# A change to a kernel

A Trainium2 kernel in Tile. Each change is traced through the code before it is run; then its result is given, and at the end why.

## The inputs

The reference program's inputs, by name, type and shape:

~~~text
L0_attn_u: float32 [8, 512, 256]
L0_attn_in_proj_w: float32 [1552, 256]
L0_attn_conv_w: float32 [1024, 1, 4]
L0_attn_conv_b: float32 [1024]
L0_attn_dt_bias: float32 [8]
L0_attn_A_log: float32 [8]
L0_attn_D: float32 [8]
L0_attn_fc_D_w: float32 [8, 512]
L0_attn_norm_w: float32 [512]
L0_attn_out_proj_w: float32 [256, 512]
L0_ffn_Wr: float32 [256, 8]
L0_ffn_br: float32 [8]
L0_ffn_W1: float32 [8, 256, 1024]
L0_ffn_b1: float32 [8, 1024]
L0_ffn_W2: float32 [8, 1024, 256]
L0_ffn_b2: float32 [8, 256]
L1_attn_Wq: float32 [256, 256]
L1_attn_Wk: float32 [256, 256]
L1_attn_Wv: float32 [256, 256]
L1_attn_Wo: float32 [256, 256]
L1_attn_W_down_kv: float32 [256, 64]
L1_attn_W_up_k: float32 [64, 256]
L1_attn_W_up_v: float32 [64, 256]
L1_ffn_router_w: float32 [8, 256]
L1_ffn_router_b: float32 [8]
L1_ffn_experts_inter: float32 [7, 256, 1024]
L1_ffn_experts_out: float32 [7, 1024, 256]
~~~

## The kernel

This version passes the check below. Parts that the changes do not touch are left out, as marked.

~~~python
from contextlib import ExitStack
import concourse.bass as bass
import concourse.tile as tile
from concourse import mybir
from concourse._compat import with_exitstack
from concourse.masks import make_identity
FP = mybir.dt.float32
I32 = mybir.dt.int32
AF = mybir.ActivationFunctionType
ALU = mybir.AluOpType
AX = mybir.AxisListType
PSUM = bass.MemoryType.PSUM
DRAM = bass.MemoryType.DRAM
P = 128
B, S, DM = 8, 512, 256
NT = B * S
NTILE = NT // P
TPB = S // P
KC = DM // P
EPS = 1e-5
DI, NH, HD, DS = 512, 8, 64, 128
HC = DI // P
NXBC = 8
NE, FF = 8, 1024
FC = FF // P
NBLK = (NT + NE * (P - 1)) // P
CAP = NT // NE
NE1 = NE - 1
NSLOT1 = NE1 * CAP
HALF = CAP // 2
AH, AD, DL = 16, 16, 64
VW = AH * (AD + 1) + 16
CLAMP = 10000.0
DECAY = 0.01 * 0.01
def bc(ap, axis, shape):
    return ap.unsqueeze(axis).to_broadcast(shape)
@with_exitstack
def tile_kernel(ctx: ExitStack, tc: tile.TileContext, t, out: bass.AP):
    nc = tc.nc
    V, A, G, T, Y = nc.vector, nc.scalar, nc.gpsimd, nc.tensor, nc.sync
    const = ctx.enter_context(tc.tile_pool(name="const", bufs=1))
    res = ctx.enter_context(tc.tile_pool(name="res", bufs=1))
    dram = ctx.enter_context(tc.tile_pool(name="dram", bufs=1, space=DRAM))
    def ctile(name, shape, dtype=FP, pool=None):
        return (pool or const).tile(shape, dtype, name=name, tag=name)
    def load(name, shape, pool=None):
        w = ctile("w_" + name, shape, pool=pool)
        Y.dma_start(out=w, in_=t[name])
        return w
    ident = ctile("ident", [P, P])
    make_identity(nc, ident)
    ones = ctile("ones", [P, P])
    G.memset(ones, 1.0)
    def triangle(name, op, cm, step):
        m = ctile(name, [P, P])
        G.affine_select(out=m, in_=ones, pattern=[[step, P]], compare_op=op, fill=0.0, base=0, channel_multiplier=cm)
        return m
# ... lines 58 to 62 left out
    G.iota(pidx, pattern=[[0, 1]], base=0, channel_multiplier=1, allow_small_or_imprecise_dtypes=True)
    iota_e = ctile("iota_e", [P, NE])
    G.iota(iota_e, pattern=[[1, NE]], base=-NE, channel_multiplier=0, allow_small_or_imprecise_dtypes=True)
    iota_t = ctile("iota_t", [P, NTILE])
    G.iota(iota_t, pattern=[[P, NTILE]], base=0, channel_multiplier=0, allow_small_or_imprecise_dtypes=True)
    iota_b = ctile("iota_b", [P, NBLK])
    G.iota(iota_b, pattern=[[1, NBLK]], base=0, channel_multiplier=0, allow_small_or_imprecise_dtypes=True)
    zero = ctile("zero", [P, DM])
    G.memset(zero, 0.0)
    x_sb = res.tile([P, NTILE, DM], FP, name="x_sb", tag="x_sb")
    xnT = res.tile([P, KC, NT], FP, name="xnT", tag="xnT")
    xd0 = dram.tile([NBLK * P, DM], FP, name="xd0", tag="xd0")
    yd0 = dram.tile([NBLK * P, DM], FP, name="yd0", tag="yd0")
    xd1 = dram.tile([NSLOT1, DM], FP, name="xd1", tag="xd1")
    yd1 = dram.tile([NSLOT1 + 1, DM], FP, name="yd1", tag="yd1")
    for b in range(B):
# ... lines 79 to 81 left out
        )
    def clear(dst, rows):
        n = rows // P
        A.dma_start(out=dst.rearrange("(p r) d -> p r d", p=P), in_=bc(zero, 1, [P, n, DM]))
    clear(xd0, NBLK * P)
    clear(xd1, NSLOT1)
    A.dma_start(out=yd1[NSLOT1 : NSLOT1 + 1, :], in_=zero[0:1, :])
    def norm_and_project(xn, w_proj, n_proj, proj, pool, psum):
        for b in range(B):
            mv = pool.tile([P, TPB, 2], FP, name="mv", tag="mv")
            for c in range(TPB):
                st = pool.tile([P, 6], FP, name="st", tag="st", bufs=4)
                V.bn_stats(st, x_sb[:, b * TPB + c, :])
                V.bn_aggr(mv[:, c, :], st)
            ve = pool.tile([P, TPB], FP, name="ve", tag="ve")
# ... lines 97 to 103 left out
            for k in range(KC):
                tp = psum.tile([P, S], FP, name="tp", tag="tp", bufs=3)
# ... lines 106 to 108 left out
            pp = psum.tile([P, TPB, n_proj], FP, name="pp", tag="pp", bufs=2)
# ... lines 110 to 116 left out
    def rsqrt(pool, v, shape):
        sq = pool.tile(shape, FP, name="rq_s", tag="rq_s")
        A.activation(sq, v, AF.Sqrt)
        r = pool.tile(shape, FP, name="rq_r", tag="rq_r")
        V.reciprocal(r, sq)
        h = pool.tile(shape, FP, name="rq_h", tag="rq_h")
        V.tensor_tensor(h, r, r, ALU.mult)
        V.tensor_tensor(h, h, v, ALU.mult)
        V.tensor_scalar(h, h, -0.5, 1.5, ALU.mult, ALU.add)
        V.tensor_tensor(r, r, h, ALU.mult)
        return r
    E3 = [P, NTILE, NE]
    def softmax_experts(pool, logits, bias):
        pr = pool.tile(E3, FP, name="pr", tag="pr")
        V.tensor_tensor(pr, logits, bc(bias, 1, E3), ALU.add)
        m = pool.tile([P, NTILE], FP, name="sm_m", tag="sm_m")
        V.tensor_reduce(m, pr, AX.X, ALU.max)
        V.tensor_tensor(pr, pr, bc(m, 2, E3), ALU.subtract)
        A.activation(pr, pr, AF.Exp)
        V.tensor_reduce(m, pr, AX.X, ALU.add)
        V.reciprocal(m, m)
        V.tensor_tensor(pr, pr, bc(m, 2, E3), ALU.mult)
        return pr
    def first_max(pool, pr, tag):
        m = pool.tile([P, NTILE], FP, name="fm_m" + tag, tag="fm_m" + tag)
        V.tensor_reduce(m, pr, AX.X, ALU.max)
        oh = pool.tile(E3, FP, name="fm_o" + tag, tag="fm_o" + tag)
        V.tensor_tensor(oh, pr, bc(m, 2, E3), ALU.is_equal)
        V.tensor_tensor(oh, oh, bc(iota_e, 1, E3), ALU.mult)
        i = pool.tile([P, NTILE], FP, name="fm_i" + tag, tag="fm_i" + tag)
        V.tensor_reduce(i, oh, AX.X, ALU.min)
        V.tensor_tensor(oh, bc(i, 2, E3), bc(iota_e, 1, E3), ALU.is_equal)
        return m, oh
    def ranks(pool, psum, mask):
        flat = mask.rearrange("p t e -> p (t e)")
        pre = psum.tile([P, NTILE * NE], FP, name="pre", tag="pp", bufs=2)
        T.matmul(pre, row_lt, flat, start=True, stop=True)
        tot = psum.tile([P, NTILE * NE], FP, name="tot", tag="pp", bufs=2)
        T.matmul(tot, ones, flat, start=True, stop=True)
        total = pool.tile(E3, FP, name="rk_t", tag="rk_t")
# ... lines 157 to 159 left out
        while sh < NTILE:
            nxt = pool.tile(E3, FP, name="rk_c", tag="rk_c", bufs=2)
# ... lines 162 to 165 left out
        rank = pool.tile(E3, FP, name="rk_r", tag="rk_r")
        V.tensor_tensor(rank, cum, total, ALU.subtract)
        V.tensor_tensor(rank, rank, pre.rearrange("p (t e) -> p t e", e=NE), ALU.add)
        n = pool.tile([P, NE], FP, name="rk_n", tag="rk_n")
        V.tensor_copy(n, cum[:, NTILE - 1, :])
        return rank, n
    def slots_of(pool, oh, where, tag):
        pick = pool.tile(E3, FP, name="so_p", tag="so_p")
        V.tensor_tensor(pick, oh, where, ALU.mult)
        s = pool.tile([P, NTILE], FP, name="so_s" + tag, tag="so_s" + tag)
        V.tensor_reduce(s, pick, AX.X, ALU.add)
        return s
    l0 = ctx.enter_context(ExitStack())
    l0c = l0.enter_context(tc.tile_pool(name="l0c", bufs=1))
# ... lines 180 to 194 left out
    sel = l0c.tile([NH, HC, P], FP, name="sel", tag="sel")
# ... lines 196 to 204 left out
    dt = l0c.tile(D3, FP, name="dt", tag="dt")
    da = l0c.tile(D3, FP, name="da", tag="da")
    gate = l0c.tile([P, NTILE], FP, name="gate", tag="gate")
    slot0 = l0c.tile([P, NTILE], I32, name="slot0", tag="slot0")
    w_idx = l0c.tile([P, NBLK], I32, name="w_idx", tag="w_idx")
    blk_oh = l0c.tile([NE, NBLK], FP, name="blk_oh", tag="blk_oh")
    xs = ctx.enter_context(ExitStack())
    xn = xs.enter_context(tc.tile_pool(name="x0", bufs=1, side="right")).tile(
        [P, NTILE, DM], FP, name="xn0", tag="xn0"
    )
    with tc.tile_pool(name="r0", bufs=2) as pool, tc.tile_pool(name="r0b", bufs=1) as big, tc.tile_pool(
        name="r0p", bufs=2, space=PSUM
    ) as psum:
        proj = big.tile([P, NTILE, 2 * NH + NE], FP, name="proj0", tag="proj0")
# ... lines 219 to 223 left out
        over = big.tile([P, NE, NTILE], FP, name="over", tag="over")
        V.tensor_tensor(over, bc(n, 2, [P, NE, NTILE]), bc(iota_t, 1, [P, NE, NTILE]), ALU.is_gt)
        nb = big.tile([P, NE], FP, name="nb", tag="nb")
        V.tensor_reduce(nb, over, AX.X, ALU.add)
        end = big.tile([P, NE], FP, name="end", tag="end")
# ... lines 229 to 231 left out
        first = big.tile([P, NE], FP, name="first", tag="first")
# ... lines 233 to 237 left out
        past = big.tile(B3, FP, name="past", tag="past")
        V.tensor_tensor(past, bc(end[:, : NE - 1], 1, B3), bc(iota_b, 2, B3), ALU.is_le)
        be = big.tile([P, NBLK], FP, name="be", tag="be")
# ... lines 241 to 249 left out
        v = big.tile(D3, FP, name="sp_v", tag="sp_v")
        V.tensor_tensor(v, proj[:, :, : 2 * NH], bc(dt_bias, 1, D3), ALU.add)
        u = big.tile(D3, FP, name="sp_u", tag="sp_u")
        A.activation(u, v, AF.Abs)
        A.activation(u, u, AF.Exp, scale=-1.0)
        z = big.tile(D3, FP, name="sp_z", tag="sp_z")
# ... lines 256 to 258 left out
        z2 = big.tile(D3, FP, name="sp_z2", tag="sp_z2")
# ... lines 260 to 269 left out
        ea = big.tile([P, 2 * NH], FP, name="ea", tag="ea")
# ... lines 271 to 273 left out
    with tc.tile_pool(name="m1", bufs=1) as p1, tc.tile_pool(name="m2", bufs=2) as p2, tc.tile_pool(
        name="mp", bufs=1, space=PSUM
    ) as psum, ExitStack() as es:
        def bank(name, shape):
            return psum.tile(shape, FP, name=name, tag="bank", bufs=4)
        def banks(name, shape):
            return psum.tile(shape, FP, name=name, tag="banks", bufs=2)
        def expert_block(j):
            xd = e2.tile([P, DM], FP, name="xd", tag="xd")
            Y.dma_start(out=xd, in_=xd0[j * P : (j + 1) * P, :])
            gat = dict(in_offset=bass.IndirectOffsetOnAxis(ap=w_idx[:, j : j + 1], axis=0), out_offset=None)
            w1 = e2.tile([P, KC * FF], FP, name="w1", tag="w1")
            G.indirect_dma_start(out=w1, in_=t["w1"], bounds_check=NE * P - 1, oob_is_err=False, **gat)
            w2 = e1.tile([P, FC * DM], FP, name="w2", tag="w2")
            G.indirect_dma_start(out=w2, in_=t["w2"], bounds_check=NE * P - 1, oob_is_err=False, **gat)
            b1 = e2.tile([P, FC], FP, name="b1", tag="b1")
            G.indirect_dma_start(out=b1, in_=t["b1"], bounds_check=NE * P - 1, oob_is_err=False, **gat)
            ohb = e2.tile([NE, P], FP, name="ohb", tag="ohb")
# ... lines 292 to 295 left out
            xdT = e2.tile([P, DM], FP, name="xdT", tag="xdT")
            A.copy(xdT, tp)
            hp = banks("h_ps", [P, FC, P])
            hT = e1.tile([P, FC, P], FP, name="hT", tag="hT")
# ... lines 300 to 314 left out
            yo = e2.tile([P, DM], FP, name="yo", tag="yo")
            A.copy(yo, yp)
            Y.dma_start(out=yd0[j * P : (j + 1) * P, :], in_=yo)
        def scan_chunk(c, d, b, xc, x_tok, b_tok, st, yT, step):
# ... lines 319 to 325 left out
            HP = [P, NH, HD]
            au = p1.tile(H3, FP, name="au", tag="au")
# ... lines 328 to 334 left out
            mt = p2.tile(H3, FP, name="mt", tag="mt")
# ... lines 336 to 338 left out
            cbm = p2.tile([P, P], FP, name="cbm", tag="cbm")
            V.tensor_tensor(cbm, cb, msk, ALU.mult)
            V.tensor_tensor(mt, mt, bc(cbm, 1, H3), ALU.mult)
            xdt = p2.tile([P, DI], FP, name="xdt", tag="xdt")
# ... lines 343 to 357 left out
            if not first:
                ar = p1.tile([P, NH, HD], FP, name="ar", tag="ar")
# ... lines 360 to 366 left out
                ex = p2.tile([P, HC, P], FP, name="ex", tag="ex")
# ... lines 368 to 373 left out
            if not last:
# ... lines 375 to 377 left out
                dec = p2.tile([P, 2, NH], FP, name="dec", tag="dec")
                A.activation(dec, dp, AF.Exp)
                xdd = p1.tile([P, DI], FP, name="xdd", tag="xdd")
# ... lines 381 to 392 left out
        def state_space(b):
            toks = slice(b * S, (b + 1) * S)
            zs = p1.tile([P, HC, S], FP, name="zs", tag="zs")
            xc = p1.tile([P, NXBC, S], FP, name="xc", tag="xc")
            for o in range(HC + NXBC):
# ... lines 398 to 406 left out
                cv = p2.tile([P, S], FP, name="cv", tag="cv")
# ... lines 408 to 413 left out
            x_tok = p1.tile([P, TPB, DI], FP, name="x_tok", tag="x_tok")
            b_tok = p1.tile([P, TPB, 2, P], FP, name="b_tok", tag="b_tok")
# ... lines 416 to 425 left out
            yT = p1.tile([P, HC, S], FP, name="yT", tag="yT")
# ... lines 427 to 429 left out
            fd = p1.tile([NH, S], FP, name="fd", tag="fd")
# ... lines 431 to 439 left out
            st = [p1.tile([P, DI], FP, name=f"st{d}", tag=f"st{d}") for d in range(2)]
# ... lines 441 to 452 left out
            ms = p2.tile([P, TPB], FP, name="ms", tag="ms")
# ... lines 454 to 461 left out
        done = 0
        for b in range(B):
            state_space(b)
            if b == 0:
                xs.close()
                e1 = es.enter_context(tc.tile_pool(name="e1", bufs=1, side="right"))
                e2 = es.enter_context(tc.tile_pool(name="e2", bufs=2, side="right"))
# ... lines 469 to 474 left out
            for i in range(NTILE - TPB if b == B - 1 else 0, NTILE if b == B - 1 else NTILE - TPB):
                yg = e2.tile([P, DM], FP, name="yg", tag="xd")
# ... lines 477 to 484 left out
    l1c = ctx.enter_context(tc.tile_pool(name="l1c", bufs=1))
    w_r = load("w_r", [P, KC, NE], l1c)
    rb = load("rb", [P, NE], l1c)
# ... lines 488 to 493 left out
    Y.dma_start(out=hv[:DL, :, :AD], in_=t["w_uv"])
    G.memset(hv[DL : DL + 1, :, AD : AD + 1], 1.0)
    NBAND = 2 * S - P
    band = l1c.tile([P, NBAND], FP, name="band", tag="band")
    G.iota(band, pattern=[[1, NBAND]], base=P - S, channel_multiplier=-1, allow_small_or_imprecise_dtypes=True)
    A.activation(band, band, AF.Abs)
    A.activation(band, band, AF.Exp, scale=-DECAY)
    slot1 = [l1c.tile([P, NTILE], I32, name=f"slot1{k}", tag=f"slot1{k}") for k in range(2)]
    wsel = [l1c.tile([P, NTILE], FP, name=f"wsel{k}", tag=f"wsel{k}") for k in range(2)]
    xn = xs.enter_context(tc.tile_pool(name="x1", bufs=1, side="right")).tile(
        [P, NTILE, DM], FP, name="xn1", tag="xn1"
    )
    with tc.tile_pool(name="r1", bufs=2) as pool, tc.tile_pool(name="r1b", bufs=1) as big, tc.tile_pool(
        name="r1p", bufs=2, space=PSUM
    ) as psum:
        proj = big.tile([P, NTILE, NE], FP, name="proj1", tag="proj1")
# ... lines 510 to 512 left out
        rest = big.tile(E3, FP, name="rest", tag="rest")
# ... lines 514 to 516 left out
        mask = big.tile(E3, FP, name="mask", tag="mask")
        for m, oh in ((m1, oh1), (m2, oh2)):
            pos = big.tile([P, NTILE], FP, name="pos", tag="pos")
# ... lines 520 to 522 left out
        rank, _ = ranks(big, psum, mask)
        noop = big.tile([P, NTILE], FP, name="noop", tag="noop")
        V.tensor_tensor(noop, pr[:, :, NE1], mask[:, :, NE1], ALU.mult)
        valid = big.tile(E3, FP, name="valid", tag="valid")
        V.tensor_scalar(valid, rank, float(CAP), None, ALU.is_lt)
        G.memset(valid[:, :, NE1 : NE1 + 1], 0.0)
        base = big.tile([P, NE], FP, name="base", tag="base")
        V.tensor_scalar(base, iota_e, float(CAP), float(NE * CAP - NSLOT1), ALU.mult, ALU.add)
        V.tensor_tensor(rank, rank, bc(base, 1, E3), ALU.add)
        for k, (m, oh) in enumerate(((m1, oh1), (m2, oh2))):
            V.tensor_tensor(oh, oh, valid, ALU.mult)
            sl = slots_of(big, oh, rank, "k")
            V.tensor_scalar(sl, sl, float(NSLOT1), None, ALU.add)
            V.tensor_copy(slot1[k], sl)
            V.tensor_copy(wsel[k], slots_of(big, oh, pr, "w"))
        for i in range(NTILE):
            xi = x_sb[:, i, :]
            V.scalar_tensor_tensor(xi, xn[:, i, :], noop[:, i : i + 1], xi, ALU.mult, ALU.add)
            for k in range(2):
                G.indirect_dma_start(
                    out=xd1, out_offset=bass.IndirectOffsetOnAxis(ap=slot1[k][:, i : i + 1], axis=0),
                    in_=xn[:, i, :], in_offset=None, bounds_check=NSLOT1 - 1, oob_is_err=False,
                )
    with tc.tile_pool(name="a1", bufs=1) as p1, tc.tile_pool(name="a2", bufs=2) as p2, tc.tile_pool(
        name="ap", bufs=1, space=PSUM
    ) as psum, ExitStack() as es:
        def bank(name, shape):
            return psum.tile(shape, FP, name=name, tag="bank", bufs=1)
        w_kv = p1.tile([P, KC, DL], FP, name="w_kv", tag="w_kv")
        w_kt = p2.tile([P, KC, DM], FP, name="w_kt", tag="qT", bufs=6)
        Y.dma_start(out=w_kt, in_=t["w_kt"])
        w_vt = p2.tile([P, KC, DM], FP, name="w_vt", tag="kT", bufs=6)
        Y.dma_start(out=w_vt, in_=t["w_vt"])
        w_dn = p1.tile([P, KC, DL], FP, name="w_dn", tag="w_dn")
        Y.dma_start(out=w_dn, in_=t["w_dn"])
        V.tensor_tensor(w_kt, w_kt, w_vt, ALU.add)
        for k in range(KC):
            wp = bank("wp", [P, DL])
            for o in range(KC):
                T.matmul(wp, w_kt[:, o, k * P : (k + 1) * P], w_dn[:, o, :], start=(o == 0), stop=(o == KC - 1))
            V.tensor_copy(w_kv[:, k, :], wp)
        def expert(e):
            w1 = e1.tile([P, KC, FF], FP, name="e_w1", tag="e_w1")
            Y.dma_start(out=w1, in_=t["ei"][e])
            w2 = e1.tile([P, FC, DM], FP, name="e_w2", tag="e_w2")
            Y.dma_start(out=w2, in_=t["eo"][e])
            for half in range(2):
                at = slice(e * CAP + half * HALF, e * CAP + (half + 1) * HALF)
                xd = e2.tile([P, 2, DM], FP, name="e_xd", tag="e_rows")
                Y.dma_start(out=xd, in_=xd1[at, :].rearrange("(c p) d -> p c d", p=P))
                xdT = e1.tile([P, KC, HALF], FP, name="e_xdT", tag="e_xdT")
                tp = bank("e_tp", [P, KC, HALF])
                for k in range(KC):
                    for c in range(2):
                        T.transpose(tp[:, k, c * P : (c + 1) * P], xd[:, c, k * P : (k + 1) * P], ident)
                A.copy(xdT, tp)
                yield
                hT = e1.tile([P, FC, HALF], FP, name="e_hT", tag="e_hT")
                for f in range(FC):
                    hp = bank("e_hp", [P, HALF])
                    for k in range(KC):
                        T.matmul(hp, w1[:, k, f * P : (f + 1) * P], xdT[:, k, :], start=(k == 0), stop=(k == KC - 1))
                    A.activation(hT[:, f, :], hp, AF.Relu)
                    yield
                yo = e2.tile([P, 2, DM], FP, name="e_yo", tag="e_rows")
                for c in range(2):
                    yp = bank("e_yp", [P, DM])
                    for f in range(FC):
                        T.matmul(yp, hT[:, f, c * P : (c + 1) * P], w2[:, f, :], start=(f == 0), stop=(f == FC - 1))
                        if f % 2 == 1 and f < FC - 1:
                            yield
                    A.copy(yo[:, c, :], yp)
                    yield
                Y.dma_start(out=yd1[at, :].rearrange("(c p) d -> p c d", p=P), in_=yo)
        def project(b, got):
            toks = slice(b * S, (b + 1) * S)
            lp = bank("lp", [DL, S])
            for k in range(KC):
                T.matmul(lp, w_kv[:, k, :], xnT[:, k, toks], start=(k == 0), stop=(k == KC - 1))
            lat = p1.tile([DL + 1, S], FP, name="lat", tag="lat")
            G.memset(lat[DL : DL + 1, :], 1.0)
            A.copy(lat[:DL, :], lp)
            yield
            for n in ("q", "k"):
                flat = p1.tile([P, KC, S], FP, name=n + "c", tag="qkc")
                for o in range(KC):
                    ps = bank(n + "p", [P, S])
                    if n == "q":
                        for k in range(KC):
                            T.matmul(
                                ps, w_q[:, k, o * P : (o + 1) * P], xnT[:, k, toks],
                                start=(k == 0), stop=(k == KC - 1),
                            )
                        A.mul(flat[:, o, :], ps, 1.0 / 16.0)
                    else:
                        T.matmul(ps, w_uk[:, o * P : (o + 1) * P], lat[:DL, :], start=True, stop=True)
                        A.copy(flat[:, o, :], ps)
                    yield
                rows = dram.tile([DM, S], FP, name=n + "d", tag=n + "d", bufs=2)
                Y.dma_start(out=rows.rearrange("(o p) s -> p o s", p=P), in_=flat)
                for g in range(4):
                    wide = p2.tile([P, S], FP, name=n + "T", tag=n + "T", bufs=6)
                    for i in range(4):
                        h = 4 * g + i
                        Y.dma_start(out=wide[32 * i : 32 * i + AD, :], in_=rows[h * AD : (h + 1) * AD, :])
                    got.append(wide)
            vt = p2.tile([P, TPB, VW], FP, name="vt", tag="vt")
            for c in range(TPB):
                vp = bank("vp", [P, VW])
                T.matmul(vp, lat[:, c * P : (c + 1) * P], w_uv, start=True, stop=True)
                A.copy(vt[:, c, :], vp)
                yield
            got.append(vt)
        def finish(b, oT):
            for c in range(TPB):
                fp = bank("fin", [P, DM])
                for j in range(KC):
                    T.matmul(fp, oT[:, j, c * P : (c + 1) * P], w_o[:, j, :], start=(j == 0), stop=(j == KC - 1))
                xi = x_sb[:, b * TPB + c, :]
                V.tensor_tensor(xi, xi, fp, ALU.add)
                yield
            finished.add(b)
            if b in combined:
                send(b)
        def send(b):
            for i in range(b * TPB, (b + 1) * TPB):
                Y.dma_start(out=out[i * P : (i + 1) * P, :], in_=x_sb[:, i, :])
        def combine(b):
            for i in range(b * TPB, (b + 1) * TPB):
                xi = x_sb[:, i, :]
                for k in range(2):
                    yg = e2.tile([P, DM], FP, name="yg1", tag="yg1")
                    G.indirect_dma_start(
                        out=yg, out_offset=None, in_=yd1,
                        in_offset=bass.IndirectOffsetOnAxis(ap=slot1[k][:, i : i + 1], axis=0),
                        bounds_check=NSLOT1, oob_is_err=False,
                    )
                    V.scalar_tensor_tensor(xi, yg, wsel[k][:, i : i + 1], xi, ALU.mult, ALU.add)
                yield
            combined.add(b)
            if b in finished:
                send(b)
        class Step:
            def __init__(self, b, g, c, inputs):
                self.b, self.g, self.c = b, g, c
                self.q, self.k, self.v = inputs[g], inputs[4 + g], inputs[8]
            def scores(self):
                cols = slice(self.c * P, (self.c + 1) * P)
                self.sp = [psum.tile([P, S], FP, name="s_ps", tag="s_ps", bufs=4) for _ in range(4)]
                for i in range(4):
                    r = slice(32 * i, 32 * i + AD)
                    T.matmul(self.sp[i], self.q[r, cols], self.k[r, :], start=True, stop=True)
            def softmax(self):
                at = S - P - self.c * P
                self.p = []
                for i in range(4):
                    s1 = p2.tile([P, S], FP, name="s1", tag="s1", bufs=8)
                    V.tensor_scalar(s1, self.sp[i], -CLAMP, CLAMP, ALU.max, ALU.min)
                    mx = p2.tile([P, 1], FP, name="mx", tag="mx", bufs=4)
                    V.tensor_tensor_reduce(
                        out=s1, in0=s1, in1=band[:, at : at + S], scale=1.0,
                        scalar=-3.0e38, op0=ALU.mult, op1=ALU.max, accum_out=mx,
                    )
                    ng = p2.tile([P, 1], FP, name="ng", tag="ng", bufs=4)
                    G.tensor_scalar(ng, mx, -1.0, None, ALU.mult)
                    A.activation(s1, s1, AF.Exp, bias=ng)
                    self.p.append(s1)
            def transpose(self, pT, heads):
                cc = self.c % 2
                for i in heads:
                    pp = psum.tile([P, TPB, P], FP, name="p_ps", tag="p_ps", bufs=2)
                    for k in range(TPB):
                        T.transpose(pp[:, k, :], self.p[i][:, k * P : (k + 1) * P], ident)
                    A.copy(pT[i][:, :, cc * P : (cc + 1) * P], pp)
            def values(self, pT, op, ks):
                half = self.c // 2
                for k in ks:
                    for i in range(4):
                        h = 4 * self.g + i
                        T.matmul(
                            op[32 * i : 32 * i + 32, half * 2 * P : (half + 1) * 2 * P],
                            self.v[:, k, h * (AD + 1) : h * (AD + 1) + 32], pT[i][:, k, :],
                            start=(k == 0), stop=(k == TPB - 1),
                        )
        def divide(g, op, od, rd, oT):
            os = p1.tile([P, S], FP, name="os", tag="os")
            V.tensor_copy(os, op)
            Y.dma_start(out=od[g].rearrange("i r s -> (i r) s"), in_=os)
            if g % 2 == 0:
                return
            j = g // 2
            sm = p2.tile([P, 32], FP, name="sm", tag="sm")
            for gg in range(2):
                Y.dma_start(out=oT[64 * gg : 64 * gg + 64, j, :], in_=od[2 * j + gg, :, :AD, :])
                Y.dma_start(
                    out=sm[64 * gg : 64 * gg + 64, :],
                    in_=od[2 * j + gg, :, AD, :].rearrange("i (p f) -> i p f", f=32),
                )
            V.reciprocal(sm, sm)
            Y.dma_start(out=rd[8 * j : 8 * j + 8, :].rearrange("h (p f) -> (h p) f", f=32), in_=sm)
            rb = p1.tile([P, S], FP, name="rb", tag="rb")
            Y.dma_start(out=rb, in_=bc(rd[8 * j : 8 * j + 8, :], 1, [8, AD, S]))
            G.tensor_tensor(oT[:, j, :], oT[:, j, :], rb, ALU.mult)
        got = []
        for _ in project(0, got):
            pass
        xs.close()
        e1 = es.enter_context(tc.tile_pool(name="f1", bufs=1, side="right"))
        e2 = es.enter_context(tc.tile_pool(name="f2", bufs=2, side="right"))
        with tc.manual_schedule(engines={mybir.EngineType.PE}):
            finished, combined = set(), set()
            urgent, idle, rows = [], [expert(e) for e in range(NE1)], [combine(b) for b in range(B)]
            def fill(n=1):
                for _ in range(n):
                    while queue := urgent or idle:
                        try:
                            next(queue[0])
                            break
                        except StopIteration:
                            queue.pop(0)
            def gather():
                try:
                    next(rows[0])
                except StopIteration:
                    rows.pop(0)
            steps = [(b, g, c) for b in range(B) for g in range(4) for c in range(TPB)]
            step = Step(*steps[0], got)
            step.scores()
            step.softmax()
            behind = None
            coming = []
            for n, (b, g, c) in enumerate(steps):
                if g == 0 and c == 0:
                    od = dram.tile([4, 4, 32, S], FP, name="od", tag="od", bufs=2)
                    rd = dram.tile([AH, S], FP, name="rd", tag="rd", bufs=2)
                    oT = p1.tile([P, KC, S], FP, name="oT", tag="oT")
                if g == 1 and c == 0 and b + 1 < B:
                    coming = []
                    urgent.append(project(b + 1, coming))
                if c == 0:
                    op = psum.tile([P, S], FP, name="o_ps", tag="o_ps", bufs=1)
                if c % 2 == 0:
                    pT = [p2.tile([P, TPB, 2 * P], FP, name="pT", tag="pT", bufs=7) for _ in range(4)]
                last = n + 1 == len(steps)
                if not last:
                    if steps[n + 1][1:] == (0, 0):
                        while urgent:
                            fill()
                        got = coming
                    ahead = Step(*steps[n + 1], got)
                    ahead.scores()
                    ahead.softmax()
                begun = n >= 6
                if begun:
                    fill(2)
                if behind:
                    behind(range(2) if c % 2 == 0 else range(2, 4))
                    if c % 2 == 1:
                        behind = None
                if begun:
                    fill()
                step.transpose(pT, (0, 1))
                if begun:
                    fill()
                step.transpose(pT, (2, 3))
                if c % 2 == 1:
                    def behind(ks, step=step, pT=pT, op=op, oT=oT, od=od, rd=rd):
                        step.values(pT, op, ks)
                        if ks[-1] == TPB - 1 and step.c == TPB - 1:
                            divide(step.g, op, od, rd, oT)
                            if step.g == 3:
                                urgent.append(finish(step.b, oT))
                    if last:
                        behind(range(4))
                if not last:
                    step = ahead
                if not idle and rows:
                    gather()
            while urgent or idle:
                fill()
            while rows:
                gather()
def layout(i):
    import numpy as np
    def rows(w):
        return w.reshape(-1, P, w.shape[-1]).transpose(1, 0, 2)
    def cols(v):
        return v.reshape(-1, P).T
    def every(v):
        return np.tile(v[None, :], (P, 1))
    w_in = i["L0_attn_in_proj_w"].T
    n_in = w_in.shape[1] - 2 * NH
    a = {
        "u": i["L0_attn_u"].reshape(NT, DM),
        "w_in": rows(w_in[:, :n_in]),
        "w_small": rows(np.concatenate([w_in[:, n_in:], i["L0_ffn_Wr"]], axis=1)),
        "w_out": rows(i["L0_attn_out_proj_w"].T),
        "norm_w": cols(i["L0_attn_norm_w"]),
        "conv_w": rows(i["L0_attn_conv_w"].reshape(-1, 4)),
        "conv_b": cols(i["L0_attn_conv_b"]),
        "d_rep": cols(np.repeat(i["L0_attn_D"], HD)),
        "d_col": i["L0_attn_D"].reshape(NH, 1),
        "fcd": rows(i["L0_attn_fc_D_w"].T),
        "dt_bias": every(np.tile(i["L0_attn_dt_bias"], 2)),
        "a_log": every(np.tile(i["L0_attn_A_log"], 2)),
        "br": every(i["L0_ffn_br"]),
        "b2": i["L0_ffn_b2"],
        "w1": i["L0_ffn_W1"].reshape(NE, KC, P, FF).transpose(0, 2, 1, 3).reshape(NE * P, KC * FF),
        "w2": i["L0_ffn_W2"].reshape(NE, FC, P, DM).transpose(0, 2, 1, 3).reshape(NE * P, FC * DM),
        "b1": i["L0_ffn_b1"].reshape(NE, FC, P).transpose(0, 2, 1).reshape(NE * P, FC),
        "w_r": rows(i["L1_ffn_router_w"].T),
        "rb": every(i["L1_ffn_router_b"]),
        "w_q": rows(i["L1_attn_Wq"]),
        "w_kt": rows(i["L1_attn_Wk"].T),
        "w_vt": rows(i["L1_attn_Wv"].T),
        "w_o": rows(i["L1_attn_Wo"]),
        "w_dn": rows(i["L1_attn_W_down_kv"]),
        "w_uk": i["L1_attn_W_up_k"],
        "w_uv": i["L1_attn_W_up_v"].reshape(DL, AH, AD),
        "ei": i["L1_ffn_experts_inter"].reshape(NE1, KC, P, FF).transpose(0, 2, 1, 3),
        "eo": i["L1_ffn_experts_out"].reshape(NE1, FC, P, DM).transpose(0, 2, 1, 3),
    }
    return {k: np.ascontiguousarray(v) for k, v in a.items()}
def build(arrays):
    import concourse.bacc as bacc
    nc = bacc.Bacc("TRN2", target_bir_lowering=False, num_devices=1)
    t = {
        k: nc.dram_tensor(f"in_{k}_dram", v.shape, mybir.dt.from_np(v.dtype), kind="ExternalInput").ap()
        for k, v in arrays.items()
    }
    out = nc.dram_tensor("out_0_dram", (NT, DM), FP, kind="ExternalOutput").ap()
    with tile.TileContext(nc) as tc:
        tile_kernel(tc, t, out)
    return nc
def kernel(**inputs):
    import numpy as np
    from concourse.bass_utils import run_bass_kernel_spmd
    arrays = layout({k: np.asarray(v) for k, v in inputs.items()})
    nc = build(arrays)
    r = run_bass_kernel_spmd(nc, [{f"in_{k}_dram": v for k, v in arrays.items()}], core_ids=[0])
    return r.results[0]["out_0_dram"].reshape(B, S, DM)
~~~

## The check

Each version is built for the chip and then run in the instruction-level simulator with its race detector on. The run must end, and the outputs must be finite and agree with the reference within bounds. A version can fail by a data race, a semaphore race, a deadlock, NaN or inf, wrong values, a read of memory that it has not written, or a refusal by the build. The simulator fills memory that was never written with NaN and refuses most reads of bytes that still belong to an earlier tile. Tile gives a tile its slot at its first write; tiles of one tag take their slots in the order in which the code first writes them, while other ready work may be reordered; a deadlock over slots is found when the kernel is built.

## Change 1, to the kernel above

~~~diff
--- before.py
+++ after.py
@@ -561,39 +561,54 @@
             for o in range(KC):
                 T.matmul(wp, w_kt[:, o, k * P : (k + 1) * P], w_dn[:, o, :], start=(o == 0), stop=(o == KC - 1))
             V.tensor_copy(w_kv[:, k, :], wp)
-        def expert(e):
+        def expert_rows(e, half):
+            at = slice(e * CAP + half * HALF, e * CAP + (half + 1) * HALF)
+            xd = e2.tile([P, 2, DM], FP, name="e_xd", tag="e_rows")
+            Y.dma_start(out=xd, in_=xd1[at, :].rearrange("(c p) d -> p c d", p=P))
+            return xd
+        def expert_w1(e):
             w1 = e1.tile([P, KC, FF], FP, name="e_w1", tag="e_w1")
             Y.dma_start(out=w1, in_=t["ei"][e])
-            w2 = e1.tile([P, FC, DM], FP, name="e_w2", tag="e_w2")
-            Y.dma_start(out=w2, in_=t["eo"][e])
-            for half in range(2):
-                at = slice(e * CAP + half * HALF, e * CAP + (half + 1) * HALF)
-                xd = e2.tile([P, 2, DM], FP, name="e_xd", tag="e_rows")
-                Y.dma_start(out=xd, in_=xd1[at, :].rearrange("(c p) d -> p c d", p=P))
-                xdT = e1.tile([P, KC, HALF], FP, name="e_xdT", tag="e_xdT")
-                tp = bank("e_tp", [P, KC, HALF])
-                for k in range(KC):
+            return w1
+        def experts():
+            w1, xd = expert_w1(0), expert_rows(0, 0)
+            for e in range(NE1):
+                w2 = e1.tile([P, FC, DM], FP, name="e_w2", tag="e_w2")
+                Y.dma_start(out=w2, in_=t["eo"][e])
+                for half in range(2):
+                    at = slice(e * CAP + half * HALF, e * CAP + (half + 1) * HALF)
+                    xdT = e1.tile([P, KC, HALF], FP, name="e_xdT", tag="e_xdT")
+                    tp = bank("e_tp", [P, KC, HALF])
+                    for k in range(KC):
+                        for c in range(2):
+                            T.transpose(tp[:, k, c * P : (c + 1) * P], xd[:, c, k * P : (k + 1) * P], ident)
+                    A.copy(xdT, tp)
+                    yield
+                    hT = e1.tile([P, FC, HALF], FP, name="e_hT", tag="e_hT")
+                    for f in range(FC):
+                        hp = bank("e_hp", [P, HALF])
+                        for k in range(KC):
+                            T.matmul(
+                                hp, w1[:, k, f * P : (f + 1) * P], xdT[:, k, :], start=(k == 0), stop=(k == KC - 1)
+                            )
+                        A.activation(hT[:, f, :], hp, AF.Relu)
+                        yield
+                    if half == 0:
+                        xd = expert_rows(e, 1)
+                    elif e + 1 < NE1:
+                        w1, xd = expert_w1(e + 1), expert_rows(e + 1, 0)
+                    yo = e2.tile([P, 2, DM], FP, name="e_yo", tag="e_rows")
                     for c in range(2):
-                        T.transpose(tp[:, k, c * P : (c + 1) * P], xd[:, c, k * P : (k + 1) * P], ident)
-                A.copy(xdT, tp)
-                yield
-                hT = e1.tile([P, FC, HALF], FP, name="e_hT", tag="e_hT")
-                for f in range(FC):
-                    hp = bank("e_hp", [P, HALF])
-                    for k in range(KC):
-                        T.matmul(hp, w1[:, k, f * P : (f + 1) * P], xdT[:, k, :], start=(k == 0), stop=(k == KC - 1))
-                    A.activation(hT[:, f, :], hp, AF.Relu)
-                    yield
-                yo = e2.tile([P, 2, DM], FP, name="e_yo", tag="e_rows")
-                for c in range(2):
-                    yp = bank("e_yp", [P, DM])
-                    for f in range(FC):
-                        T.matmul(yp, hT[:, f, c * P : (c + 1) * P], w2[:, f, :], start=(f == 0), stop=(f == FC - 1))
-                        if f % 2 == 1 and f < FC - 1:
-                            yield
-                    A.copy(yo[:, c, :], yp)
-                    yield
-                Y.dma_start(out=yd1[at, :].rearrange("(c p) d -> p c d", p=P), in_=yo)
+                        yp = bank("e_yp", [P, DM])
+                        for f in range(FC):
+                            T.matmul(
+                                yp, hT[:, f, c * P : (c + 1) * P], w2[:, f, :], start=(f == 0), stop=(f == FC - 1)
+                            )
+                            if f % 2 == 1 and f < FC - 1:
+                                yield
+                        A.copy(yo[:, c, :], yp)
+                        yield
+                    Y.dma_start(out=yd1[at, :].rearrange("(c p) d -> p c d", p=P), in_=yo)
         def project(b, got):
             toks = slice(b * S, (b + 1) * S)
             lp = bank("lp", [DL, S])
@@ -638,8 +653,10 @@
                 fp = bank("fin", [P, DM])
                 for j in range(KC):
                     T.matmul(fp, oT[:, j, c * P : (c + 1) * P], w_o[:, j, :], start=(j == 0), stop=(j == KC - 1))
+                fo = e2.tile([P, DM], FP, name="fo", tag="row1", bufs=4)
+                A.copy(fo, fp)
                 xi = x_sb[:, b * TPB + c, :]
-                V.tensor_tensor(xi, xi, fp, ALU.add)
+                G.tensor_tensor(xi, xi, fo, ALU.add)
                 yield
             finished.add(b)
             if b in combined:
@@ -647,46 +664,56 @@
         def send(b):
             for i in range(b * TPB, (b + 1) * TPB):
                 Y.dma_start(out=out[i * P : (i + 1) * P, :], in_=x_sb[:, i, :])
-        def combine(b):
-            for i in range(b * TPB, (b + 1) * TPB):
-                xi = x_sb[:, i, :]
+        def combine():
+            held = []
+            for i in range(NTILE):
+                held.append((i, [e2.tile([P, DM], FP, name="yg1", tag="row1", bufs=4) for _ in range(2)]))
                 for k in range(2):
-                    yg = e2.tile([P, DM], FP, name="yg1", tag="yg1")
                     G.indirect_dma_start(
-                        out=yg, out_offset=None, in_=yd1,
+                        out=held[-1][1][k], out_offset=None, in_=yd1,
                         in_offset=bass.IndirectOffsetOnAxis(ap=slot1[k][:, i : i + 1], axis=0),
                         bounds_check=NSLOT1, oob_is_err=False,
                     )
-                    V.scalar_tensor_tensor(xi, yg, wsel[k][:, i : i + 1], xi, ALU.mult, ALU.add)
                 yield
-            combined.add(b)
-            if b in finished:
-                send(b)
+                if i:
+                    add(*held.pop(0))
+            add(*held.pop(0))
+        def add(i, yg):
+            xi = x_sb[:, i, :]
+            for k in range(2):
+                V.scalar_tensor_tensor(xi, yg[k], wsel[k][:, i : i + 1], xi, ALU.mult, ALU.add)
+            b = i // TPB
+            if i % TPB == TPB - 1:
+                combined.add(b)
+                if b in finished:
+                    send(b)
         class Step:
             def __init__(self, b, g, c, inputs):
                 self.b, self.g, self.c = b, g, c
                 self.q, self.k, self.v = inputs[g], inputs[4 + g], inputs[8]
             def scores(self):
                 cols = slice(self.c * P, (self.c + 1) * P)
-                self.sp = [psum.tile([P, S], FP, name="s_ps", tag="s_ps", bufs=4) for _ in range(4)]
+                at = S - P - self.c * P
+                sp = [psum.tile([P, S], FP, name="s_ps", tag="s_ps", bufs=4) for _ in range(4)]
                 for i in range(4):
                     r = slice(32 * i, 32 * i + AD)
-                    T.matmul(self.sp[i], self.q[r, cols], self.k[r, :], start=True, stop=True)
-            def softmax(self):
-                at = S - P - self.c * P
-                self.p = []
+                    T.matmul(sp[i], self.q[r, cols], self.k[r, :], start=True, stop=True)
+                self.p = [p2.tile([P, S], FP, name="s1", tag="s1", bufs=12) for _ in range(4)]
+                self.ng = []
                 for i in range(4):
-                    s1 = p2.tile([P, S], FP, name="s1", tag="s1", bufs=8)
-                    V.tensor_scalar(s1, self.sp[i], -CLAMP, CLAMP, ALU.max, ALU.min)
-                    mx = p2.tile([P, 1], FP, name="mx", tag="mx", bufs=4)
+                    V.tensor_scalar(self.p[i], sp[i], -CLAMP, CLAMP, ALU.max, ALU.min)
+                for i in range(4):
+                    mx = p2.tile([P, 1], FP, name="mx", tag="mx", bufs=12)
                     V.tensor_tensor_reduce(
-                        out=s1, in0=s1, in1=band[:, at : at + S], scale=1.0,
+                        out=self.p[i], in0=self.p[i], in1=band[:, at : at + S], scale=1.0,
                         scalar=-3.0e38, op0=ALU.mult, op1=ALU.max, accum_out=mx,
                     )
-                    ng = p2.tile([P, 1], FP, name="ng", tag="ng", bufs=4)
+                    ng = p2.tile([P, 1], FP, name="ng", tag="ng", bufs=12)
                     G.tensor_scalar(ng, mx, -1.0, None, ALU.mult)
-                    A.activation(s1, s1, AF.Exp, bias=ng)
-                    self.p.append(s1)
+                    self.ng.append(ng)
+            def exps(self, heads):
+                for i in heads:
+                    A.activation(self.p[i], self.p[i], AF.Exp, bias=self.ng[i])
             def transpose(self, pT, heads):
                 cc = self.c % 2
                 for i in heads:
@@ -694,9 +721,9 @@
                     for k in range(TPB):
                         T.transpose(pp[:, k, :], self.p[i][:, k * P : (k + 1) * P], ident)
                     A.copy(pT[i][:, :, cc * P : (cc + 1) * P], pp)
-            def values(self, pT, op, ks):
+            def values(self, pT, op):
                 half = self.c // 2
-                for k in ks:
+                for k in range(TPB):
                     for i in range(4):
                         h = 4 * self.g + i
                         T.matmul(
@@ -704,10 +731,11 @@
                             self.v[:, k, h * (AD + 1) : h * (AD + 1) + 32], pT[i][:, k, :],
                             start=(k == 0), stop=(k == TPB - 1),
                         )
-        def divide(g, op, od, rd, oT):
-            os = p1.tile([P, S], FP, name="os", tag="os")
-            V.tensor_copy(os, op)
+        def divide(b, g, op, od, rd, oT):
+            os = p1.tile([P, S], FP, name="os", tag="row", bufs=2)
+            A.copy(os, op)
             Y.dma_start(out=od[g].rearrange("i r s -> (i r) s"), in_=os)
+            yield
             if g % 2 == 0:
                 return
             j = g // 2
@@ -718,90 +746,97 @@
                     out=sm[64 * gg : 64 * gg + 64, :],
                     in_=od[2 * j + gg, :, AD, :].rearrange("i (p f) -> i p f", f=32),
                 )
+            yield
             V.reciprocal(sm, sm)
             Y.dma_start(out=rd[8 * j : 8 * j + 8, :].rearrange("h (p f) -> (h p) f", f=32), in_=sm)
-            rb = p1.tile([P, S], FP, name="rb", tag="rb")
+            rb = p1.tile([P, S], FP, name="rb", tag="row", bufs=2)
             Y.dma_start(out=rb, in_=bc(rd[8 * j : 8 * j + 8, :], 1, [8, AD, S]))
+            yield
+            yield
             G.tensor_tensor(oT[:, j, :], oT[:, j, :], rb, ALU.mult)
+            yield
+            if g == 3:
+                urgent.append(finish(b, oT))
         got = []
         for _ in project(0, got):
             pass
         xs.close()
         e1 = es.enter_context(tc.tile_pool(name="f1", bufs=1, side="right"))
         e2 = es.enter_context(tc.tile_pool(name="f2", bufs=2, side="right"))
-        with tc.manual_schedule(engines={mybir.EngineType.PE}):
+        ENG = mybir.EngineType
+        with tc.manual_schedule(engines={ENG.PE, ENG.DVE, ENG.Activation, ENG.Pool, ENG.SP}):
             finished, combined = set(), set()
-            urgent, idle, rows = [], [expert(e) for e in range(NE1)], [combine(b) for b in range(B)]
-            def fill(n=1):
-                for _ in range(n):
-                    while queue := urgent or idle:
-                        try:
-                            next(queue[0])
-                            break
-                        except StopIteration:
-                            queue.pop(0)
-            def gather():
-                try:
-                    next(rows[0])
-                except StopIteration:
-                    rows.pop(0)
+            urgent, idle, chains = [], [experts()], []
+            rows = combine()
+            def fill():
+                while queue := urgent or idle:
+                    try:
+                        next(queue[0])
+                        return True
+                    except StopIteration:
+                        queue.pop(0)
+                return False
             steps = [(b, g, c) for b in range(B) for g in range(4) for c in range(TPB)]
-            step = Step(*steps[0], got)
-            step.scores()
-            step.softmax()
-            behind = None
-            coming = []
-            for n, (b, g, c) in enumerate(steps):
-                if g == 0 and c == 0:
-                    od = dram.tile([4, 4, 32, S], FP, name="od", tag="od", bufs=2)
-                    rd = dram.tile([AH, S], FP, name="rd", tag="rd", bufs=2)
-                    oT = p1.tile([P, KC, S], FP, name="oT", tag="oT")
-                if g == 1 and c == 0 and b + 1 < B:
-                    coming = []
-                    urgent.append(project(b + 1, coming))
-                if c == 0:
-                    op = psum.tile([P, S], FP, name="o_ps", tag="o_ps", bufs=1)
-                if c % 2 == 0:
-                    pT = [p2.tile([P, TPB, 2 * P], FP, name="pT", tag="pT", bufs=7) for _ in range(4)]
-                last = n + 1 == len(steps)
-                if not last:
-                    if steps[n + 1][1:] == (0, 0):
-                        while urgent:
-                            fill()
-                        got = coming
-                    ahead = Step(*steps[n + 1], got)
-                    ahead.scores()
-                    ahead.softmax()
+            N = len(steps)
+            done = []
+            pT, op, pair = {}, {}, None
+            inputs = {0: got}
+            for n in range(N + 3):
+                if n < N:
+                    b, g, c = steps[n]
+                    if (g, c) == (1, 0) and b + 1 < B:
+                        inputs[b + 1] = []
+                        urgent.append(project(b + 1, inputs[b + 1]))
+                    if (g, c) == (0, 0):
+                        od = dram.tile([4, 4, 32, S], FP, name="od", tag="od", bufs=2)
+                        rd = dram.tile([AH, S], FP, name="rd", tag="rd", bufs=2)
+                        scratch = (od, rd)
+                    now = Step(b, g, c, inputs[b])
+                    now.scratch = scratch
+                    done.append(now)
+                    now.scores()
+                for chain in list(chains):
+                    if next(chain, "end") == "end":
+                        chains.remove(chain)
                 begun = n >= 6
                 if begun:
-                    fill(2)
-                if behind:
-                    behind(range(2) if c % 2 == 0 else range(2, 4))
-                    if c % 2 == 1:
-                        behind = None
+                    fill()
+                if 1 <= n <= N:
+                    done[n - 1].exps((0, 1))
+                m = n - 2
+                if m >= 0 and m % 2 == 0 and m >= 2:
+                    s = done[m - 1]
+                    if s.c == 1:
+                        s_op = psum.tile([P, S], FP, name="o_ps", tag="o_ps", bufs=1)
+                    s.values(s_pT, s_op)
+                    if s.c == TPB - 1:
+                        if s.g == 0:
+                            oT = p1.tile([P, KC, S], FP, name="oT", tag="oT")
+                        chains.append(divide(s.b, s.g, s_op, *s.scratch, oT))
+                        next(chains[-1])
+                if 0 <= m < N:
+                    if m % 2 == 0:
+                        s_pT = [p2.tile([P, TPB, 2 * P], FP, name="pT", tag="pT", bufs=5) for _ in range(4)]
+                    done[m].transpose(s_pT, (0, 1))
                 if begun:
                     fill()
-                step.transpose(pT, (0, 1))
+                if 1 <= n <= N:
+                    done[n - 1].exps((2,))
+                if 0 <= m < N:
+                    done[m].transpose(s_pT, (2, 3))
+                if 1 <= n <= N:
+                    done[n - 1].exps((3,))
                 if begun:
-                    fill()
-                step.transpose(pT, (2, 3))
-                if c % 2 == 1:
-                    def behind(ks, step=step, pT=pT, op=op, oT=oT, od=od, rd=rd):
-                        step.values(pT, op, ks)
-                        if ks[-1] == TPB - 1 and step.c == TPB - 1:
-                            divide(step.g, op, od, rd, oT)
-                            if step.g == 3:
-                                urgent.append(finish(step.b, oT))
-                    if last:
-                        behind(range(4))
-                if not last:
-                    step = ahead
-                if not idle and rows:
-                    gather()
-            while urgent or idle:
-                fill()
-            while rows:
-                gather()
+                    if not fill():
+                        next(rows, None)
+                    if n % 2 and not fill():
+                        next(rows, None)
+            while fill() or chains:
+                for chain in list(chains):
+                    if next(chain, "end") == "end":
+                        chains.remove(chain)
+            for _ in rows:
+                pass
 def layout(i):
     import numpy as np
     def rows(w):
~~~

### Trace

1. Hunks in order.
- `expert(e)` becomes one generator `experts()`; `e_w1` (pool `f1`, 1 slot) and `e_rows` (2 slots) are loaded ahead.
- `finish`: PSUM `fp` is copied to `fo` (tag `row1`, 4 slots); the add moves to GpSimd.
- `combine()` is one generator holding `yg1` pairs, also tag `row1`, with `add` one tile late.
- `Step`: `s1` 8→12 slots, `mx`/`ng` 12; `exps` is split off.
- `values` does all `k` at once; `divide` yields; `os` and `rb` share tag `row` (2 slots).
- Driver: `manual_schedule` now covers PE, DVE, ACT, Pool and SP; `pT` 7→5; `while urgent: fill()` is removed.

2. Space per partition. `s1` +4×2 KiB = +8; `pT` tiles are 4×256×4 B = 4 KiB, −8; `row` 2×2 KiB equals `os`+`rb`; `row1` 4 KiB against `yg1` 2 KiB, +2; `mx`/`ng` add 16 tiny slots. Growth is under 3 KiB; the total cannot be formed. PSUM stays 1+4+2+1 = 8 banks.

3. Legality. `G.tensor_tensor(xi, xi, fo)` has SBUF operands only; `A.copy(fo, fp)` and `A.copy(os, op)` read PSUM on ScalarE, which has that port.

4. Is `inputs[b]` full without the drain? `project` yields 1+2+2+4 = 9 times; the tenth `next` appends `vt`. An iteration has 3 fills (n even) or 4 (n odd). `project(1)` is queued at n=4, and fills at n=6,7,8 give 3+4+3 = 10. `Step(1,0,0)` is built at n=16.
For later b: the last `values` of batch b−1 runs at m−1 = 16b−1, n = 16b+2. `divide` resumes at 16b+3 (loads `sm`), +4 (reciprocal), +5, +6 (multiply), +7 (appends `finish`). `project(b+1)` starts at 16b+4 and uses 3+4+3 fills, ending at +6. `finish` runs at +7 and +8. All are done before 16b+16.

5. `s1`, 12 slots. At `scores(n)` steps n, n−1, n−2 are live: 12. The new four reuse the slots of n−3, whose transposes were issued in iteration n−1. `s_ps` is freed by the clamps in the same `scores`.

6. `pT`, 5 slots. At even m, `s.values(s_pT, s_op)` stands before the new `s_pT` list, so it reads the old four, and their readers precede the new transposes on PE. Last trip: n = 130, m = 128, s = `done[127]`, c = 3. `s_op` is made at c = 1, after `A.copy(os, op)` of the previous group. Halves of one bank run one after the other, each head in its own quadrant; the second `start` clears bits, and the Trainium skill, "PSUM — Partial Sum Buffer", states the data stay.

7. `qT`/`kT`, 6 slots. Tile t = 4b+g waits for t−6. `project(b+1)` writes t = 4b+4..4b+7, needing 4b−2..4b+1 released. Tile 4b+1 is read by `scores` at n = 16b+4..16b+7, yet the load of 4b+7 is issued at about 16b+4 to 16b+6. So SP, now in fixed order, stalls until `scores(16b+7)` on PE. Does PE need a later SP DMA before that?
Behind the stall sit the k stores, waiting on nothing on PE ahead, and `divide(b−1, 3)` DMAs. At 16b+4 the fills give lat, q0, q1; the q loads are issued at the first fill of 16b+5, after the chain step of +4 (`rd`, `rb`). That same `next` goes on to k: `flat` of tag `qkc` waits on the q store, which precedes the stall. k0, k1 follow; the third fill of +5 issues the k store and loads, then `vt`. PE's `vp` matmuls need `lat` and a `vt` slot (2 slots; `vt` of b−1 was last read at 16b+2). PE reaches `scores(16b+6)` and `scores(16b+7)` reading tiles g = 1 of batch b, long loaded. `values` at 16b+6 ends g = 0: `A.copy(os, op)` needs a `row` slot.

8. `row`, 2 slots, in order of writing: os(g2) at 16b−2, os(g3) at 16b+2, rb at +4, os(g0) at +6. The last needs os(g3) released by its store, issued at +2, ahead of the stall. Its own store stands behind the stall, but only the `os` two tiles later waits on it. Next os(g1) at +10 needs rb released by the multiply at +6, issued earlier on Pool; `rb` was loaded ahead of the stall.

9. Does expert work land in the stall? Fills at 16b+5 and +6 are all `project` (the tenth `next` is the third fill of +6 and returns through `StopIteration` into `idle`): that fill pops `project` and runs one `experts` step. Correction to step 4: 3+4 = 7 fills, then at +6 the eighth, ninth, and tenth, which continues into `idle`. That step comes before `scores(16b+7)` on PE, so it must not need a DMA issued behind the stall. Rows and `w1` were fetched ahead, before 16b+4, unless this step issues them, and then they are used later. `w2` differs: it is issued at the start of expert e, in the same `next` as transposes that use only the prefetched `xd`. One step is therefore safe for b ≥ 1.

10. Batch b = 0: fills begin at n = 6. n = 6: lat, q0, q1. n = 7: `scores(7)` is issued first, then the q loads. Here `w_kt` took one `qT` slot and was released early. No stall remains.

11. `row1`, 4 slots. On the resume for i+1, `add(i−1)` runs, then pair i+1 is gathered: after each `yield` with i ≥ 1, pairs i−1 and i are live, 4 slots. Experts take 14 halves × (1+8+8) = 238 fills. Supply is 3.5 per iteration, 56 per batch, less about 14 for `project` and `finish`: about 42. Experts end near batch 5 to 6, n ≈ 95. From then `next(rows)` runs 1.5 times per iteration whenever `urgent` is empty; 32 tiles need about 22 free iterations. Starting near n = 95, by n = 100 several pairs are gathered; `project(7)` fills 100..102; `finish(5)` starts at n = 103 with four `yg1` tiles held.

12. `A.copy(fo, fp)` at n = 103 needs a fifth `row1` slot. The oldest pair is released by `add` on DVE, issued only at the next `next(rows)`, after `finish` ends, at n = 104's last fill. On DVE that `add` stands behind the clamps of `scores(104)`. These need PE's score matmuls of 104, which stand behind the second `fin` group at n = 103; that needs the single `bank` slot, released by the blocked `A.copy`. Cycle: ACT copy → `add` → DVE clamps 104 → PE scores 104 → `fin` c = 1 → ACT copy.
Recount of the start: n = 6..102 holds 49×3+48×4 = 339 fills; `project` 7×9 = 63, `finish(0..4)` 20; 256 remain, over 238. Experts end about 18 fills earlier, near n = 95..97, with `project(7)` excluded from 100. Rows get at least n = 98, 99: three calls, so i ≥ 1.

13. Data order: `yd1` stores all precede the gathers; `send` needs both sets. No fault there.

14. Weighing. The one fault is the slot cycle on `row1` between held `yg1` pairs and `fo`, fixed by the manual order on PE, DVE and ACT on every schedule. The build is expected to report it as a deadlock.

Verdict before the run: it deadlocks (chance of passing: 6 in 100).

### Result

The version deadlocked.

~~~text
DeadlockException: Deadlock detected!
Tile lp_11759 (needed by I-11760, InstMatmult from kernel.py::616) is waiting for a slot of tag 'bank' of pool 'ap' (bufs=1); all of that tag's slots are held by e_yp_11718.
If the tiles on a line above must be live at the same time, raise bufs= for their tag or give some of them another tag.
  line 896, in kernel: nc = build(arrays)
  line 889, in build: with tile.TileContext(nc) as tc:
~~~

## Trying a fix

The message names `lp` waiting for the one `bank` slot, held by `e_yp`. `experts()` yields after f = 1, 3 and 5 while `yp` is incomplete, and `fill` then prefers `urgent`, so PE gets `lp` before the matmuls that complete `yp`. The old driver gave 64 fills a batch, less 13, hence 51 = 3 × 17 expert steps: a constant, safe phase. The change gives 56 less 13, or 43. Before `project(3)` at n = 36, 83 steps have run; 83 mod 17 = 15 lies inside the c = 1 group. The repair here is to finish an open group first, for `project` and `finish` alike; PSUM has no ninth bank. Step 12's `row1` cycle is separate: while `fo` shares their tag, held pairs need adding before `fo` is written. Draining them in `finish` costs no space.

~~~diff
--- before.py
+++ after.py
@@ -606,5 +606,5 @@
                             )
                             if f % 2 == 1 and f < FC - 1:
-                                yield
+                                yield True
                         A.copy(yo[:, c, :], yp)
                         yield
@@ -650,4 +650,6 @@
             got.append(vt)
         def finish(b, oT):
+            while held:
+                add(*held.pop(0))
             for c in range(TPB):
                 fp = bank("fin", [P, DM])
@@ -665,6 +667,6 @@
             for i in range(b * TPB, (b + 1) * TPB):
                 Y.dma_start(out=out[i * P : (i + 1) * P, :], in_=x_sb[:, i, :])
+        held = []
         def combine():
-            held = []
             for i in range(NTILE):
                 held.append((i, [e2.tile([P, DM], FP, name="yg1", tag="row1", bufs=4) for _ in range(2)]))
@@ -676,7 +678,8 @@
                     )
                 yield
-                if i:
+                if len(held) > 1:
                     add(*held.pop(0))
-            add(*held.pop(0))
+            while held:
+                add(*held.pop(0))
         def add(i, yg):
             xi = x_sb[:, i, :]
@@ -768,9 +771,10 @@
             finished, combined = set(), set()
             urgent, idle, chains = [], [experts()], []
+            busy = []
             rows = combine()
             def fill():
-                while queue := urgent or idle:
+                while queue := (not busy and urgent) or idle:
                     try:
-                        next(queue[0])
+                        busy[:] = filter(None, [next(queue[0])])
                         return True
                     except StopIteration:
~~~

An open `e_yp` now reaches its `A.copy` before any urgent bank tile. That delays `project` by at most three fills, so its nine steps still end well before the next batch. The drain frees all four `row1` slots before `fo`, and at most two pairs are held afterwards. No tile or space is added. The remaining risk is the SP stall on `qT`/`kT`, which the delay shifts slightly. Chance of passing: 77 in 100.

The patched version passed the check.

The pass confirms that completing an open `yp` group before `urgent` work removes the `bank` deadlock; it was not run on a chip. The patch cures the fault and keeps the change. Given up: `project` and `finish` can start up to three fills later, and pending adds lose their one-tile delay when `finish` starts. No run tested the `row1` drain alone, so neither that cycle nor its mend is proven.

## Why change 1 failed

The rule, from the code and the message: where the engine order is fixed, the first write of a tile must not stand ahead of work that the release of the slot it needs waits for. Before the change nothing marked these yields either; only the fill count protected them. While expert steps were left, switches to `project` after `project(1)`, which came before any expert step, fell at yield 9 of a half and switches to `finish` at yield 3, with no `yp` open at either.

On a chip. The build stops while the instructions are being ordered, so no program exists and nothing reaches a chip.

The trace in hindsight. The outcome was reached by a wrong cause. Steps 11 and 12 decided it, on a `row1` cycle at n = 103; the build named `bank`, by count at n = 36. No step asked where `experts()` stood when `urgent` took over.

- Step 7, "Behind the stall sit the k stores, waiting on nothing on PE ahead, and `divide(b−1, 3)` DMAs": false for `divide(b−1, 3)`; its DMAs are issued at 16b+2 to 16b+4, ahead of the q loads at 16b+5, as the same step goes on to say of `rd` and `rb`.
- Step 8, "only the `os` two tiles later waits on it": false; the tile two after os(g0) in tag `row` is the `rb` of g1, at 16b+12.
- Step 14, "The one fault is the slot cycle on `row1`": false; `lp` waits on `e_yp` 67 iterations earlier.

The `row1` cycle follows from the code but was not run alone; the patched version drains `held` before `fo` is written. The `qT`/`kT` stall of steps 7 to 10 caused no deadlock in the patched version, which leaves those tiles and their slots as they were and can issue their loads up to three fills later.

To carry over. When generators interleaved in a fixed engine order share a tag, find every `yield` at which a tile of that tag still has work to come, and do not switch there to work that needs more slots than are free, unless the work that frees the others waits, directly or through other work, neither on the first writes that need them nor on anything queued behind those writes. After any change to the fill counts, recount where the generator stands at each switch to another queue.
